# A change to a kernel

A Trainium2 kernel in Tile. Each change is traced through the code before it is run; then its result is given, and at the end why.

## The inputs

The reference program's inputs, by name, type and shape:

~~~text
x: float32 [8, 256, 256]
ctx_1024: float32 [8, 77, 256]
fside_BxS2_0: float32 [8, 77]
mask_BxS2_bk0: bool [8, 77]
g_xattn: float32 [4]
g_ffn: float32 [4]
L0_xattn_Wq: float32 [256, 256]
L0_xattn_bq: float32 [256]
L0_xattn_Wk: float32 [256, 256]
L0_xattn_bk: float32 [256]
L0_xattn_Wv: float32 [256, 256]
L0_xattn_bv: float32 [256]
L0_ffn_gate_w: float32 [8, 256]
L0_ffn_gate_bias: float32 [8]
L0_ffn_w1: float32 [8, 256, 256]
L0_ffn_w3: float32 [8, 256, 256]
L0_ffn_w2: float32 [8, 256, 256]
L0_ffn_sw1: float32 [512, 256]
L0_ffn_sw3: float32 [512, 256]
L0_ffn_sw2: float32 [256, 512]
L1_xattn_Wq: float32 [256, 256]
L1_xattn_Wk: float32 [256, 256]
L1_xattn_Wv: float32 [256, 256]
L1_xattn_Wo: float32 [256, 256]
L1_ffn_centroids: float32 [8, 256]
L1_ffn_ln_g: float32 [8, 256]
L1_ffn_ln_b: float32 [8, 256]
L1_ffn_w1: float32 [8, 256, 1024]
L1_ffn_b1: float32 [8, 1024]
L1_ffn_w2: float32 [8, 1024, 256]
L1_ffn_b2: float32 [8, 256]
L2_xattn_ln_x_g: float32 [256]
L2_xattn_ln_x_b: float32 [256]
L2_xattn_ln_l_g: float32 [256]
L2_xattn_ln_l_b: float32 [256]
L2_xattn_q_gamma: float32 [64]
L2_xattn_k_gamma: float32 [64]
L2_xattn_W_q: float32 [256, 256]
L2_xattn_W_kv: float32 [256, 512]
L2_xattn_W_out: float32 [256, 256]
L2_xattn_b_out: float32 [256]
L2_ffn_Ws1: float32 [256, 128]
L2_ffn_Ws2: float32 [128, 256]
L2_ffn_W1: float32 [8, 256, 128]
L2_ffn_W2: float32 [8, 128, 256]
L2_ffn_Wr: float32 [256, 8]
L3_xattn_Wq: float32 [256, 256]
L3_xattn_bq: float32 [256]
L3_xattn_Wkv: float32 [256, 512]
L3_xattn_bkv: float32 [512]
L3_xattn_Wp: float32 [256, 256]
L3_xattn_bp: float32 [256]
L3_ffn_Wg: float32 [256, 8]
L3_ffn_bg: float32 [8]
L3_ffn_We: float32 [8, 256, 256]
L3_ffn_be: float32 [8, 256]
~~~

## The kernel

This version passes the check below. Parts that the changes do not touch are left out, as marked.

~~~python
from contextlib import ExitStack
import concourse.bass as bass
import concourse.tile as tile
from concourse import mybir
from concourse.masks import make_identity
from concourse._compat import with_exitstack
F32 = mybir.dt.float32
AF = mybir.ActivationFunctionType
ALU = mybir.AluOpType
AX = mybir.AxisListType
P = 128
B, S, S2, D = 8, 256, 77, 256
NT = B * S // P
NB = 4
TB = NT // NB
E = 8
EPS = 1e-5
NEG = -3.0e38
COLS = {}
_n = 0
for _name, _w in (
    ("L0_bq", 2), ("L0_bk", 2), ("L1_b1", 64), ("L1_ln_g", 16), ("L1_ln_b", 16),
# ... lines 23 to 27 left out
NCOLS = _n
ROWS = {}
# ... lines 30 to 36 left out
NROWS = _n
def skewed(works):
    live = []
    works = iter(works)
    more = True
    while more or live:
        new = next(works, None) if more else None
        if new is None:
            more = False
        else:
            live.insert(0, new)
        for w in list(live):
            if next(w, "end") == "end":
                live.remove(w)
@with_exitstack
def tile_gated_blocks(ctx: ExitStack, tc: tile.TileContext, a, out):
    nc = tc.nc
    const = ctx.enter_context(tc.tile_pool(name="const", bufs=1))
    wpool = ctx.enter_context(tc.tile_pool(name="w", bufs=2))
    act = ctx.enter_context(tc.tile_pool(name="act", bufs=2))
    small = ctx.enter_context(tc.tile_pool(name="small", bufs=4))
    ps2 = ctx.enter_context(tc.tile_pool(name="ps2", bufs=2, space=bass.MemoryType.PSUM))
    ps1 = ctx.enter_context(tc.tile_pool(name="ps1", bufs=4, space=bass.MemoryType.PSUM))
    def two_banks(name):
        return ps2.tile([P, 2, 512], F32, tag="two", name=name)
    def one_bank(name):
        return ps1.tile([P, 512], F32, tag="one", name=name)
    x = [const.tile([P, D], F32, tag=f"x{t}", name=f"x{t}") for t in range(NT)]
    x_in = a["x"].rearrange("b (s p) d -> (b s) p d", p=P)
    x_out = out.rearrange("b (s p) d -> (b s) p d", p=P)
    rows = const.tile([P, NROWS], F32, tag="rows", name="rows")
    nc.sync.dma_start(out=rows, in_=a["rows"].partition_broadcast(P))
    for t in range(TB):
        nc.sync.dma_start(out=x[t], in_=x_in[t])
    cols = const.tile([P, NCOLS], F32, tag="cols", name="cols")
    nc.sync.dma_start(out=cols, in_=a["cols"])
    ctxT = const.tile([P, 2, B * S2], F32, tag="ctxT", name="ctxT")
    nc.sync.dma_start(out=ctxT, in_=a["ctxT"])
    def load_attn_weights(layer):
        w = wpool.tile([P, 2, 1024], F32, tag="wattn", bufs=1, name=f"wattn{layer}")
        src = a[f"wattn{layer}"]
        nc.sync.dma_start(out=w[:, :, : src.shape[2]], in_=src)
        return w
    wattn0 = load_attn_weights(0)
    for t in range(TB, NT):
        nc.sync.dma_start(out=x[t], in_=x_in[t])
    gatew = const.tile([P, 4, 2, E], F32, tag="gatew", name="gatew")
    nc.sync.dma_start(out=gatew, in_=a["gatew"])
    ebias = const.tile([E, 2, D], F32, tag="ebias", name="ebias")
    nc.sync.dma_start(out=ebias, in_=a["ebias"])
    ident = const.tile([P, P], F32, tag="ident", name="ident")
    make_identity(nc, ident)
    eps = const.tile([P, 1], F32, tag="eps", name="eps")
    nc.gpsimd.memset(eps, EPS)
    desc = const.tile([P, 1, E], F32, tag="desc", name="desc")
    for e in range(E):
        nc.gpsimd.memset(desc[:, :, e : e + 1], float(E - e))
    head8 = const.tile([P, 8], F32, tag="head8", name="head8")
    nc.gpsimd.memset(head8, 1.0)
    nc.gpsimd.affine_select(
        out=head8, in_=head8, compare_op=ALU.is_ge, fill=0.0, base=0,
        pattern=[[-16, 8]], channel_multiplier=1,
    )
    nc.gpsimd.affine_select(
        out=head8, in_=head8, compare_op=ALU.is_ge, fill=0.0, base=15,
        pattern=[[16, 8]], channel_multiplier=-1,
    )
    head4 = const.tile([P, 4], F32, tag="head4", name="head4")
    nc.gpsimd.tensor_tensor(head4, head8[:, 0:4], head8[:, 4:8], ALU.add)
    def col(name, i=0, n=P):
        return cols[:n, COLS[name] + i : COLS[name] + i + 1]
    def row(name, n=P):
        lo, hi = ROWS[name]
        return rows[:n, lo:hi]
    th = const.tile([P, 8], F32, tag="th", name="th")
    nc.scalar.activation(th, row("g"), AF.Tanh)
    def add_scaled(t, y, scale):
        nc.vector.scalar_tensor_tensor(x[t], y, scale, x[t], ALU.mult, ALU.add)
    def normalize(src, dst, n, np_=P, name=""):
        mv = small.tile([P, 8, 2], F32, tag="mv", name=f"mv{name}")
        for j in range(n):
            st = small.tile([P, 6], F32, tag="st", name=f"st{name}_{j}")
            nc.vector.bn_stats(st[:np_], src(j))
            nc.vector.bn_aggr(mv[:np_, j, :], st[:np_])
        sd = small.tile([P, 8], F32, tag="sd", name=f"sd{name}")
        nc.scalar.activation(sd[:np_, :n], mv[:np_, :n, 1], AF.Sqrt, bias=eps[:np_])
        rs = small.tile([P, 8], F32, tag="rs", name=f"rs{name}")
        nc.vector.reciprocal(rs[:np_, :n], sd[:np_, :n])
        for j in range(n):
            nc.vector.tensor_scalar(
                dst(j), src(j), mv[:np_, j, 0:1], rs[:np_, j : j + 1], ALU.subtract, ALU.mult
            )
    def norm_block(blk, name):
        xn = act.tile([P, TB, D], F32, tag="xn", name=f"xn_{name}_{blk}")
        normalize(lambda j: x[blk * TB + j], lambda j: xn[:, j, :], TB, name=f"{name}_{blk}")
        return xn
    def transposed(src, name):
        pt = two_banks(f"pt_{name}")
        for c in range(2):
            for j in range(TB):
                nc.tensor.transpose(
                    pt[:, c, j * P : (j + 1) * P], src[:, j, c * P : (c + 1) * P], ident
                )
        return pt
    def to_features(xn, name):
        pt = transposed(xn, name)
        xT = act.tile([P, 2, 512], F32, tag="xT", bufs=6, name=f"xT_{name}")
        nc.scalar.copy(xT[:, 0, :], pt[:, 0, :])
        nc.vector.tensor_copy(xT[:, 1, :], pt[:, 1, :])
        return xT
    def context_keys(w, bias, name):
        kT = act.tile([P, 2, B * S2], F32, tag="kT", bufs=1, name=f"kT_{name}")
# ... lines 149 to 166 left out
    def context_values(w, bias, heads, name):
        hd = D // heads
        v = act.tile([S2, B, heads, hd + 1], F32, tag="v", bufs=1, name=f"v_{name}")
# ... lines 170 to 188 left out
    def queries(w, xT, finish, name):
        qT = act.tile([P, 2, 512], F32, tag="features", bufs=3, name=f"qT_{name}")
        pq = two_banks(f"pq_{name}")
        for c in range(2):
            for dc in range(2):
                nc.tensor.matmul(
                    pq[:, c, :], w[:, dc, c * P : (c + 1) * P], xT[:, dc, :],
                    start=(dc == 0), stop=(dc == 1),
                )
            finish(qT[:, c, :], pq[:, c, :], c)
        return qT
    def project_out(t, av, heads, w, gate, name):
        hd = D // heads
        avv = av[:, : heads * (hd + 1)].rearrange("p (h d) -> p h d", d=hd + 1)
        rec = small.tile([P, 16, 1], F32, tag="rec", name=f"rec_{name}_{t}")
        nc.vector.reciprocal(rec[:, :heads, :], avv[:, :, hd : hd + 1])
        o = act.tile([P, D], F32, tag="o", name=f"o_{name}_{t}")
# ... lines 206 to 215 left out
        oT = act.tile([P, 2, P], F32, tag="oT", name=f"oT_{name}_{t}")
        nc.scalar.copy(oT.rearrange("p c q -> p (c q)"), po[:, :D])
        yield
        py = one_bank(f"py_{name}_{t}")
# ... lines 220 to 224 left out
    def attention0():
        w = wattn0
        gate = th[:, 0:1]
        kT = context_keys(w, "L0_bk", "L0")
        v = context_values(w, "L0_bv", 1, "L0")
        def work(b, qT):
            q0 = (b % 2) * 2
            ps = one_bank(f"s_L0_{b}")
            psv = ps[:, : 2 * S2].rearrange("p (j k) -> p j k", k=S2)
            for j in range(2):
                for c in range(2):
                    nc.tensor.matmul(
                        psv[:, j, :],
                        qT[:, c, (q0 + j) * P : (q0 + j + 1) * P],
                        kT[:, c, b * S2 : (b + 1) * S2],
                        start=(c == 0),
                        stop=(c == 1),
                    )
            m = small.tile([P, 16, 1], F32, tag="m", name=f"m_L0_{b}")
            nc.vector.tensor_reduce(m[:, :2, :], psv, AX.X, ALU.max)
            sp = act.tile([P, 16, S2], F32, tag="sp", name=f"sp_L0_{b}")
            nc.vector.tensor_tensor(
                sp[:, :2, :], psv, m[:, :2, :].to_broadcast([P, 2, S2]), ALU.subtract
            )
            yield
            pt = one_bank(f"spt_L0_{b}")
            for j in range(2):
                nc.tensor.transpose(pt[:S2, j * P : (j + 1) * P], sp[:, j, :], ident)
            pT = act.tile([S2, 2 * P], F32, tag="h", name=f"pT_L0_{b}")
            nc.scalar.activation(pT, pt[:S2, : 2 * P], AF.Exp)
            yield
            for j in range(2):
                t = 2 * b + j
                av = one_bank(f"av_L0_{t}")
                nc.tensor.matmul(
                    av[:, : D + 1], pT[:, j * P : (j + 1) * P], v[:, b, 0, :], start=True, stop=True
                )
                rec = small.tile([P, 1], F32, tag="rec0", name=f"rec_L0_{t}")
                nc.vector.reciprocal(rec, av[:, D : D + 1])
                nc.vector.tensor_scalar(rec, rec, gate, None, ALU.mult)
                add_scaled(t, av[:, :D], rec)
        def works():
            for blk in range(NB):
                xT = to_features(norm_block(blk, "A0"), f"A0_{blk}")
                qT = queries(
                    w, xT,
                    lambda o, i, c: nc.vector.tensor_scalar(o, i, col("L0_bq", c), None, ALU.add),
                    f"L0_{blk}",
                )
                for b in (2 * blk, 2 * blk + 1):
                    yield work(b, qT)
        skewed(works())
    def attention16(layer, w, gate, kbias, vbias, q_finish, key_bias, out_bias):
        L = f"L{layer}"
        kT = context_keys(w, kbias, L)
        v = context_values(w, vbias, 16, L)
        def block_keys(b):
            kd = act.tile([P, 2, 4, S2], F32, tag="kd", name=f"kd_{L}_{b}")
            for c in range(2):
                nc.gpsimd.tensor_tensor(
                    kd[:, c],
                    kT[:, c : c + 1, b * S2 : (b + 1) * S2].to_broadcast([P, 4, S2]),
                    head4.unsqueeze(2).to_broadcast([P, 4, S2]),
                    ALU.mult,
                )
            return kd
        def work(t, qT, kd):
            b, j = t // 2, t % TB
            sp = act.tile([P, 16, S2], F32, tag="sp", name=f"sp_{L}_{t}")
            m = small.tile([P, 16, 1], F32, tag="m", name=f"m_{L}_{t}")
            for c in range(2):
                ps = two_banks(f"s_{L}_{t}_{c}")
                for h in range(2):
                    nc.tensor.matmul(
                        ps[:, h, : 4 * S2],
                        qT[h * 64 : (h + 1) * 64, c, j * P : (j + 1) * P],
                        kd[h * 64 : (h + 1) * 64, c].rearrange("p h k -> p (h k)"),
                        start=True,
                        stop=True,
                    )
                psv = ps[:, :, : 4 * S2].rearrange("p a (h k) -> p a h k", k=S2)
                spc = sp[:, 8 * c : 8 * c + 8, :]
                spv = spc.rearrange("p (a h) k -> p a h k", a=2)
                mc = m[:, 8 * c : 8 * c + 8, :]
                if key_bias is None:
                    nc.vector.tensor_reduce(
                        mc.rearrange("p (a h) k -> p a h k", a=2), psv, AX.X, ALU.max
                    )
                    for h in range(2):
                        nc.vector.tensor_tensor(
                            spv[:, h], psv[:, h],
                            mc[:, 4 * h : 4 * h + 4, :].to_broadcast([P, 4, S2]), ALU.subtract,
                        )
                else:
                    kb = row(key_bias)[:, b * S2 : (b + 1) * S2].unsqueeze(1)
                    for h in range(2):
                        nc.vector.tensor_tensor(
                            spv[:, h], psv[:, h], kb.to_broadcast([P, 4, S2]), ALU.add
                        )
                    nc.vector.tensor_reduce(mc, spc, AX.X, ALU.max)
                    nc.gpsimd.tensor_tensor(spc, spc, mc.to_broadcast([P, 8, S2]), ALU.subtract)
            yield
            pT = act.tile([S2, 16, P], F32, tag="h", name=f"pT_{L}_{t}")
            for g in range(4):
                pt = one_bank(f"spt_{L}_{t}_{g}")
                for i in range(4):
                    nc.tensor.transpose(pt[:S2, i * P : (i + 1) * P], sp[:, 4 * g + i, :], ident)
                nc.scalar.activation(
                    pT[:, 4 * g : 4 * g + 4, :].rearrange("p h q -> p (h q)"), pt[:S2, :], AF.Exp
                )
            yield
            av = one_bank(f"av_{L}_{t}")
            for h in range(16):
                nc.tensor.matmul(
                    av[:, h * 17 : (h + 1) * 17], pT[:, h, :], v[:, b, h, :], start=True, stop=True
                )
            yield from project_out(t, av, 16, w, gate, L)
        def works():
            for blk in range(NB):
                xn = norm_block(blk, f"A{layer}")
                if out_bias is not None:
                    for t in range(blk * TB, (blk + 1) * TB):
                        nc.gpsimd.tensor_tensor(x[t], x[t], out_bias, ALU.add)
                qT = queries(w, to_features(xn, f"A{layer}_{blk}"), q_finish, f"{L}_{blk}")
                for t in range(blk * TB, (blk + 1) * TB):
                    if t % 2 == 0:
                        kd = block_keys(t // 2)
                    yield work(t, qT, kd)
        skewed(works())
    def rms_scales(ss, np_, n, name):
        nc.scalar.activation(ss[:np_, :n], ss[:np_, :n], AF.Sqrt, scale=1.0 / 64.0)
        nc.vector.tensor_scalar(ss[:np_, :n], ss[:np_, :n], 1e-8, None, ALU.max)
        nc.vector.reciprocal(ss[:np_, :n], ss[:np_, :n])
    def attention2(w):
        gate = th[:, 2:3]
        half = B * S2 // 2
        kept = const.tile([P, B, S2], mybir.dt.uint8, tag="kept", name="kept")
# ... lines 362 to 364 left out
        away = const.tile([P, B, S2], F32, tag="away", name="away")
        nc.vector.tensor_scalar(away, kept, 1.0, -NEG, ALU.subtract, ALU.mult)
        bout = const.tile([P, D], F32, tag="bout", name="bout2")
        nc.vector.tensor_scalar(bout, row("L2_bout"), gate, None, ALU.mult)
        cx = act.tile([S2, B, D], F32, tag="h", name="cx")
        nc.sync.dma_start(out=cx, in_=a["ctx"])
        normalize(lambda b: cx[:, b, :], lambda b: cx[:, b, :], B, S2, "cx")
        cxT = act.tile([P, 2, B * S2], F32, tag="kT", bufs=1, name="cxT")
# ... lines 373 to 384 left out
        vc = act.tile([S2, B, 4, 65], F32, tag="v", bufs=1, name="vc")
        nc.gpsimd.memset(vc[:, :, :, 64:65], 1.0)
        ssc = small.tile([P, 32], F32, tag="ss", name="ssc")
        for b in range(B):
# ... lines 389 to 396 left out
            sq = act.tile([P, 512], F32, tag="sq", name=f"sq_cx_{b}")
# ... lines 398 to 407 left out
        kcT = act.tile([P, 2, B * S2], F32, tag="kT", bufs=1, name="kcT")
# ... lines 409 to 420 left out
        def work(t, qT, kT, vl):
            b, j = t // 2, t % TB
            j0 = (b % 2) * 2
            sp = act.tile([P, 4, S2 + S], F32, tag="sp", name=f"sp_L2_{t}")
            m = small.tile([P, 16, 1], F32, tag="m", name=f"m_L2_{t}")
            for c in range(2):
                ps = two_banks(f"s_L2_{t}_{c}")
                for h in range(2):
                    q = qT[h * 64 : (h + 1) * 64, c, j * P : (j + 1) * P]
                    nc.tensor.matmul(
                        ps[:, h, :S2], q, kcT[h * 64 : (h + 1) * 64, c, b * S2 : (b + 1) * S2],
                        start=True, stop=True,
                    )
                    nc.tensor.matmul(
                        ps[:, h, S2 : S2 + S], q,
                        kT[h * 64 : (h + 1) * 64, c, j0 * P : (j0 + 2) * P],
                        start=True, stop=True,
                    )
                nc.vector.tensor_tensor(
                    ps[:, :, :S2], ps[:, :, :S2], away[:, b : b + 1, :].to_broadcast([P, 2, S2]),
                    ALU.add,
                )
                mc = m[:, 2 * c : 2 * c + 2, :]
                nc.vector.tensor_reduce(mc, ps[:, :, : S2 + S], AX.X, ALU.max)
                nc.vector.tensor_tensor(
                    sp[:, 2 * c : 2 * c + 2, :], ps[:, :, : S2 + S],
                    mc.to_broadcast([P, 2, S2 + S]), ALU.subtract,
                )
            yield
            pT = act.tile([P, 3, 4, P], F32, tag="h", name=f"pT_L2_{t}")
            chunks = ((0, S2), (S2, P), (S2 + P, P))
            for ck, (k0, kn) in enumerate(chunks):
                pt = one_bank(f"spt_L2_{t}_{ck}")
                for h in range(4):
                    nc.tensor.transpose(
                        pt[:kn, h * P : (h + 1) * P], sp[:, h, k0 : k0 + kn], ident
                    )
                nc.scalar.activation(
                    pT[:kn, ck].rearrange("p h q -> p (h q)"), pt[:kn, :], AF.Exp
                )
            yield
            av = one_bank(f"av_L2_{t}")
            for h in range(4):
                for ck, (k0, kn) in enumerate(chunks):
                    nc.tensor.matmul(
                        av[:, h * 65 : (h + 1) * 65],
                        pT[:kn, ck, h, :],
                        vc[:, b, h, :] if ck == 0 else vl[:, j0 + ck - 1, h, :],
                        start=(ck == 0),
                        stop=(ck == 2),
                    )
            yield from project_out(t, av, 4, w, gate, "L2")
        def works():
            for blk in range(NB):
                xn = norm_block(blk, "A2")
                normalize(lambda j: xn[:, j, :], lambda j: xn[:, j, :], TB, name=f"B2_{blk}")
                for t in range(blk * TB, (blk + 1) * TB):
                    nc.gpsimd.tensor_tensor(x[t], x[t], bout, ALU.add)
                pt = transposed(xn, f"A2_{blk}")
                lnT = act.tile([P, 2, 512], F32, tag="xT", bufs=6, name=f"lnT_{blk}")
                for c in range(2):
                    nc.vector.tensor_scalar(
                        lnT[:, c, :], pt[:, c, :], col("L2_lg", c), col("L2_lb", c),
                        ALU.mult, ALU.add,
                    )
                qk = act.tile([P, TB, 512], F32, tag="h", name=f"qk_{blk}")
                vl = act.tile([P, TB, 4, 65], F32, tag="vl", name=f"vl_{blk}")
                nc.gpsimd.memset(vl[:, :, :, 64:65], 1.0)
                ss = small.tile([P, 32], F32, tag="ss", name=f"ss_{blk}")
                for j in range(TB):
                    pq = two_banks(f"pq_L2_{blk}_{j}")
                    for dc in range(2):
                        nc.tensor.matmul(
                            pq[:, 0, :], lnT[:, dc, j * P : (j + 1) * P], w[:, dc, 0:512],
                            start=(dc == 0), stop=(dc == 1),
                        )
                    for dc in range(2):
                        nc.tensor.matmul(
                            pq[:, 1, :D], lnT[:, dc, j * P : (j + 1) * P], w[:, dc, 512:768],
                            start=(dc == 0), stop=(dc == 1),
                        )
                    nc.vector.tensor_copy(qk[:, j, :], pq[:, 0, :])
                    sq = act.tile([P, 512], F32, tag="sq", name=f"sq_{blk}_{j}")
                    nc.scalar.activation(sq, pq[:, 0, :], AF.Square)
                    nc.scalar.copy(
                        vl[:, j, :, :64], pq[:, 1, :D].rearrange("p (h d) -> p h d", d=64)
                    )
                    nc.vector.tensor_reduce(
                        ss[:, 8 * j : 8 * j + 8], sq.rearrange("p (h d) -> p h d", d=64),
                        AX.X, ALU.add,
                    )
                rms_scales(ss, P, 32, f"{blk}")
                qkv = qk.rearrange("p j (h d) -> p (j h) d", d=64)
                nc.vector.tensor_tensor(
                    qkv, qkv, ss.unsqueeze(2).to_broadcast([P, 32, 64]), ALU.mult
                )
                qT = act.tile([P, 2, 512], F32, tag="features", bufs=3, name=f"qT_L2_{blk}")
                kT = act.tile([P, 2, 512], F32, tag="features", bufs=3, name=f"kT_L2_{blk}")
                pt = transposed(qk[:, :, 0:D], f"q2_{blk}")
                for c in range(2):
                    nc.vector.tensor_scalar(
                        qT[:, c, :], pt[:, c, :], col("L2_qg"), 0.125, ALU.mult, ALU.mult
                    )
                pt = transposed(qk[:, :, D : 2 * D], f"k2_{blk}")
                for c in range(2):
                    nc.scalar.activation(kT[:, c, :], pt[:, c, :], AF.Copy, scale=col("L2_kg"))
                for t in range(blk * TB, (blk + 1) * TB):
                    yield work(t, qT, kT, vl)
        skewed(works())
    def routing_logits(layer, xTs):
        pg = one_bank(f"pg_{layer}")
        pgv = pg[:, : NT * E].rearrange("p (t e) -> p t e", e=E)
# ... lines 533 to 542 left out
    def rt(name, n=E):
        return small.tile([P, NT, n], F32, tag=f"route{n}", bufs=10 if n == E else 8, name=name)
    def over_experts(v):
        return v.to_broadcast([P, NT, E])
    def first_best(s, name):
        best = rt(f"best_{name}", 1)
        nc.vector.tensor_reduce(best, s, AX.X, ALU.max)
        hot = rt(f"hot_{name}")
        nc.vector.tensor_tensor(hot, s, over_experts(best), ALU.is_equal)
        nc.vector.tensor_tensor(hot, hot, desc.to_broadcast([P, NT, E]), ALU.mult)
        place = rt(f"place_{name}", 1)
        nc.vector.tensor_reduce(place, hot, AX.X, ALU.max)
        nc.vector.tensor_tensor(hot, hot, over_experts(place), ALU.is_equal)
        return best, hot
    def two_best(s, name):
        best1, hot1 = first_best(s, f"{name}_1")
        rest = rt(f"rest_{name}")
        nc.vector.scalar_tensor_tensor(rest, hot1, NEG, s, ALU.mult, ALU.add)
        best2, hot2 = first_best(rest, f"{name}_2")
        return best1, hot1, best2, hot2
    def softmax8(s, name):
        m = rt(f"sm_m_{name}", 1)
        nc.vector.tensor_reduce(m, s, AX.X, ALU.max)
        p = rt(f"sm_{name}")
        nc.vector.tensor_tensor(p, s, over_experts(m), ALU.subtract)
        nc.scalar.activation(p, p, AF.Exp)
        z = rt(f"sm_z_{name}", 1)
        nc.vector.tensor_reduce(z, p, AX.X, ALU.add)
        nc.vector.reciprocal(z, z)
        nc.vector.tensor_tensor(p, p, over_experts(z), ALU.mult)
        return p
    def gates_tile(layer):
        return const.tile([P, NT, E], F32, tag=f"gates{layer}", name=f"gates{layer}")
    def add_expert_bias(gates, which, name):
        for blk in range(NB):
            pt = one_bank(f"pgt_{name}_{blk}")
            for j in range(TB):
                nc.tensor.transpose(
                    pt[:E, j * P : (j + 1) * P], gates[:, blk * TB + j, :], ident
                )
            gT = act.tile([E, 512], F32, tag="features", bufs=3, name=f"gT_{name}_{blk}")
            nc.scalar.copy(gT, pt[:E, :])
            for j in range(TB):
                t = blk * TB + j
                pb = one_bank(f"pb_{name}_{t}")
                nc.tensor.matmul(
                    pb[:, :D], gT[:, j * P : (j + 1) * P], ebias[:, which, :], start=True, stop=True
                )
                nc.vector.tensor_tensor(x[t], pb[:, :D], x[t], ALU.add)
    def expert_weights(name, src):
        w = wpool.tile([P, 4096], F32, tag="wexp", name=name)
        n = src.shape[1]
        nc.sync.dma_start(out=w[:, :n], in_=src)
        return w
    def down(blk, hT, nf, w2, gate, name):
        for j in range(TB):
            t = blk * TB + j
            py = one_bank(f"py_{name}_{t}")
            for f in range(nf):
                nc.tensor.matmul(
                    py[:, :D], hT[:, f, j * P : (j + 1) * P], w2[:, f, :],
                    start=(f == 0), stop=(f == nf - 1),
                )
            add_scaled(t, py[:, :D], gate(t))
    def experts0():
        tg = th[:, 4:5]
        xTs = [to_features(norm_block(blk, "F0"), f"F0_{blk}") for blk in range(NB)]
# ... lines 610 to 614 left out
        _, hot1, _, hot2 = two_best(picked, "F0")
        nc.vector.tensor_tensor(hot1, hot1, hot2, ALU.add)
        gates = gates_tile(0)
        nc.vector.tensor_tensor(gates, hot1, scores, ALU.mult)
        nc.vector.tensor_scalar(gates, gates, tg, None, ALU.mult)
        def work(e, blk, w, nf):
            name = f"F0_{e}_{blk}"
            n = nf * P
            w1 = w[:, : 2 * n].rearrange("p (c f) -> p c f", c=2)
            w3 = w[:, 2 * n : 4 * n].rearrange("p (c f) -> p c f", c=2)
            w2 = w[:, 4 * n : 6 * n].rearrange("p (f d) -> p f d", d=D)
            hT = act.tile([P, 8, 512], F32, tag="h", name=f"hT_{name}")
            for f in range(nf):
                pu = two_banks(f"pu_{name}_{f}")
                for i, wi in enumerate((w1, w3)):
                    for dc in range(2):
                        nc.tensor.matmul(
                            pu[:, i, :], wi[:, dc, f * P : (f + 1) * P], xTs[blk][:, dc, :],
                            start=(dc == 0), stop=(dc == 1),
                        )
                nc.scalar.activation(hT[:, f, :], pu[:, 0, :], AF.Silu)
                nc.vector.tensor_tensor(hT[:, f, :], hT[:, f, :], pu[:, 1, :], ALU.mult)
            yield
            gate = (lambda t: tg) if e == E else (lambda t: gates[:, t, e : e + 1])
            down(blk, hT, nf, w2, gate, name)
        def works():
            w = expert_weights("w0_s", a["w0s"])
            for blk in range(NB):
                yield work(E, blk, w, 4)
            for e in range(E):
                w = expert_weights(f"w0_{e}", a["w0"][e])
                for blk in range(NB):
                    yield work(e, blk, w, 2)
        skewed(works())
    def experts1():
        tg = th[:, 5:6]
        xTs, nTs = [], []
        for blk in range(NB):
            xf = norm_block(blk, "F1")
            for j in range(TB):
                add_scaled(blk * TB + j, xf[:, j, :], tg)
            xTs.append(to_features(xf, f"F1_{blk}"))
            if blk == 0:
                pg = one_bank("pg_1")
                pgv = pg[:, : NT * E].rearrange("p (t e) -> p t e", e=E)
            for j in range(TB):
                for dc in range(2):
                    nc.tensor.matmul(
                        pgv[:, blk * TB + j, :],
                        xTs[blk][:, dc, j * P : (j + 1) * P],
                        gatew[:, 1, dc, :],
                        start=(dc == 0),
                        stop=(dc == 1),
                    )
            normalize(lambda j: xf[:, j, :], lambda j: xf[:, j, :], TB, name=f"G1_{blk}")
            nTs.append(to_features(xf, f"G1_{blk}"))
        best, hot = first_best(pgv, "F1")
        nc.scalar.activation(best, best, AF.Sigmoid)
        nc.vector.tensor_scalar(best, best, tg, None, ALU.mult)
        gates = gates_tile(1)
        nc.vector.tensor_tensor(gates, hot, over_experts(best), ALU.mult)
        add_expert_bias(gates, 0, "F1")
        def work(e, blk, w):
            name = f"F1_{e}_{blk}"
            w1 = w[:, :2048].rearrange("p (c f) -> p c f", c=2)
            w2 = w[:, 2048:].rearrange("p (f d) -> p f d", d=D)
            xl = act.tile([P, 2, 512], F32, tag="features", bufs=3, name=f"xl_{name}")
            for c in range(2):
                nc.vector.tensor_scalar(
                    xl[:, c, :], nTs[blk][:, c, :],
                    col("L1_ln_g", 2 * e + c), col("L1_ln_b", 2 * e + c), ALU.mult, ALU.add,
                )
            hT = act.tile([P, 8, 512], F32, tag="h", name=f"hT_{name}")
            for f in range(8):
                if f % 2 == 0:
                    pu = two_banks(f"pu_{name}_{f}")
                for dc in range(2):
                    nc.tensor.matmul(
                        pu[:, f % 2, :], w1[:, dc, f * P : (f + 1) * P], xl[:, dc, :],
                        start=(dc == 0), stop=(dc == 1),
                    )
                nc.scalar.activation(
                    hT[:, f, :], pu[:, f % 2, :], AF.Relu, bias=col("L1_b1", 8 * e + f)
                )
            yield
            down(blk, hT, 8, w2, lambda t: gates[:, t, e : e + 1], name)
        def works():
            for e in range(E):
                w = expert_weights(f"w1_{e}", a["w1"][e])
                for blk in range(NB):
                    yield work(e, blk, w)
        skewed(works())
    def experts2():
        tg = th[:, 6:7]
        w1t = expert_weights("w2_up", a["w2u"])
        w2t = expert_weights("w2_down", a["w2d"])
        w1 = w1t[:, : 2 * 9 * P].rearrange("p (c f) -> p c f", c=2)
        w2 = w2t[:, : 9 * D].rearrange("p (f d) -> p f d", d=D)
        xTs = [to_features(norm_block(blk, "F2"), f"F2_{blk}") for blk in range(NB)]
        logits = rt("logits2")
        nc.vector.tensor_copy(logits, routing_logits(2, xTs))
        best1, hot1, best2, hot2 = two_best(logits, "F2")
        ratio = rt("ratio2", 1)
        nc.vector.tensor_tensor(ratio, best2, best1, ALU.subtract)
        nc.scalar.activation(ratio, ratio, AF.Exp)
        p1 = rt("p1_2", 1)
        nc.vector.tensor_scalar(p1, ratio, 1.0, None, ALU.add)
        nc.vector.reciprocal(p1, p1)
        nc.vector.tensor_tensor(ratio, ratio, p1, ALU.mult)
        nc.vector.tensor_tensor(hot1, hot1, over_experts(p1), ALU.mult)
        nc.vector.tensor_tensor(hot2, hot2, over_experts(ratio), ALU.mult)
        nc.vector.tensor_tensor(hot1, hot1, hot2, ALU.add)
        gates = gates_tile(2)
        nc.vector.tensor_scalar(gates, hot1, 1.0, tg, ALU.is_ge, ALU.mult)
        def work(blk, experts, name):
            hT = act.tile([P, 8, 512], F32, tag="h", name=f"hT_{name}")
            for i, e in enumerate(experts):
                if i % 2 == 0:
                    pu = two_banks(f"pu_{name}_{i}")
                for dc in range(2):
                    nc.tensor.matmul(
                        pu[:, i % 2, :], w1[:, dc, e * P : (e + 1) * P], xTs[blk][:, dc, :],
                        start=(dc == 0), stop=(dc == 1),
                    )
                r = act.tile([P, 512], F32, tag="sq", name=f"r_{name}_{i}")
                nc.vector.tensor_scalar(r, pu[:, i % 2, :], 0.0, None, ALU.max)
                nc.scalar.activation(hT[:, i, :], r, AF.Square)
            yield
            for i, e in enumerate(experts):
                gate = (lambda t: tg) if e == E else (lambda t: gates[:, t, e : e + 1])
                down(blk, hT[:, i : i + 1, :], 1, w2[:, e : e + 1, :], gate, f"{name}_{i}")
        def works():
            for blk in range(NB):
                yield work(blk, (8, 0, 1, 2, 3), f"F2_{blk}a")
                yield work(blk, (4, 5, 6, 7), f"F2_{blk}b")
        skewed(works())
    def experts3():
        tg = th[:, 7:8]
        w = expert_weights("w3", a["w3"])
        wv = w.rearrange("p (c o) -> p c o", c=2)
        xTs = [to_features(norm_block(blk, "F3"), f"F3_{blk}") for blk in range(NB)]
        logits = rt("logits3")
        nc.vector.tensor_tensor(
            logits, routing_logits(3, xTs),
            row("L3_bg").unsqueeze(1).to_broadcast([P, NT, E]), ALU.add,
        )
        p = softmax8(logits, "F3")
        _, hot1, _, hot2 = two_best(p, "F3")
        nc.vector.tensor_tensor(hot1, hot1, hot2, ALU.add)
        gates = gates_tile(3)
        nc.vector.tensor_tensor(gates, hot1, p, ALU.mult)
        z = rt("z3", 1)
        nc.vector.tensor_reduce(z, gates, AX.X, ALU.add)
        nc.vector.reciprocal(z, z)
        nc.vector.tensor_scalar(z, z, tg, None, ALU.mult)
        nc.vector.tensor_tensor(gates, gates, over_experts(z), ALU.mult)
        add_expert_bias(gates, 1, "F3")
        for t in range(NT):
            for e in range(0, E, 2):
                py = one_bank(f"py_F3_{t}_{e}")
                for dc in range(2):
                    nc.tensor.matmul(
                        py,
                        xTs[t // TB][:, dc, (t % TB) * P : (t % TB + 1) * P],
                        wv[:, dc, e * D : (e + 2) * D],
                        start=(dc == 0),
                        stop=(dc == 1),
                    )
                for i in range(2):
                    add_scaled(t, py[:, i * D : (i + 1) * D], gates[:, t, e + i : e + i + 1])
            nc.sync.dma_start(out=x_out[t], in_=x[t])
    attention0()
    wattn1 = load_attn_weights(1)
    experts0()
    attention16(
        1, wattn1, th[:, 1:2], None, None,
        lambda o, i, c: nc.scalar.mul(o, i, 0.25), "fside", None,
    )
    wattn2 = load_attn_weights(2)
    experts1()
    attention2(wattn2)
    wattn3 = load_attn_weights(3)
    experts2()
    bp = const.tile([P, D], F32, tag="bout", name="bout3")
    nc.vector.tensor_scalar(bp, row("L3_bp"), th[:, 3:4], None, ALU.mult)
    attention16(
        3, wattn3, th[:, 3:4], "L3_bk", "L3_bv",
        lambda o, i, c: nc.vector.tensor_scalar(o, i, col("L3_bq", c), 0.25, ALU.add, ALU.mult),
        None, bp,
    )
    experts3()
def _layout(i):
    import numpy as np
    def split(w):
        return w.reshape(-1, P, w.shape[-1]).transpose(1, 0, 2)
    def flat(*ws):
        return np.concatenate([split(w).reshape(P, -1) for w in ws], axis=1)
    def features(v):
        return v.reshape(-1, P).T
    def twice(v):
        return np.concatenate([v, v]).reshape(P, 1)
    a = {}
    a["x"] = i["x"]
    ctx = i["ctx_1024"]
# ... lines 819 to 823 left out
    for layer, ws in enumerate(
        (
# ... lines 826 to 828 left out
            (
                i["L3_xattn_Wq"], kv[:, :, 0].reshape(D, D), kv[:, :, 1].reshape(D, D),
                i["L3_xattn_Wp"],
            ),
        )
    ):
        a[f"wattn{layer}"] = split(np.concatenate(ws, axis=1))
    a["gatew"] = np.stack(
        [
            split(w)
# ... lines 839 to 841 left out
        ],
        axis=1,
    )
    a["ebias"] = np.stack([i["L1_ffn_b2"], i["L3_ffn_be"]], axis=1)
    a["w0"] = np.stack(
        [
            flat(i["L0_ffn_w1"][e].T, i["L0_ffn_w3"][e].T, i["L0_ffn_w2"][e].T)
# ... lines 849 to 851 left out
    a["w0s"] = flat(i["L0_ffn_sw1"].T, i["L0_ffn_sw3"].T, i["L0_ffn_sw2"].T)
    a["w1"] = np.stack([flat(i["L1_ffn_w1"][e], i["L1_ffn_w2"][e]) for e in range(E)])
    up = np.concatenate([*i["L2_ffn_W1"], i["L2_ffn_Ws1"]], axis=1)
    a["w2u"] = flat(up)
    a["w2d"] = flat(np.concatenate([*i["L2_ffn_W2"], i["L2_ffn_Ws2"]], axis=0))
    a["w3"] = flat(np.concatenate([w.T for w in i["L3_ffn_We"]], axis=1))
    cols = {
        "L0_bq": features(i["L0_xattn_bq"]),
        "L0_bk": features(i["L0_xattn_bk"]),
        "L1_b1": features(i["L1_ffn_b1"]),
        "L1_ln_g": features(i["L1_ffn_ln_g"]),
        "L1_ln_b": features(i["L1_ffn_ln_b"]),
        "L2_xg": features(i["L2_xattn_ln_x_g"]),
        "L2_xb": features(i["L2_xattn_ln_x_b"]),
        "L2_lg": features(i["L2_xattn_ln_l_g"]),
        "L2_lb": features(i["L2_xattn_ln_l_b"]),
        "L2_qg": twice(i["L2_xattn_q_gamma"]),
        "L2_kg": twice(i["L2_xattn_k_gamma"]),
        "L3_bq": features(i["L3_xattn_bq"]),
        "L3_bk": features(bkv[:, 0].reshape(-1)),
    }
    a["cols"] = np.concatenate([cols[n] for n in COLS], axis=1)
# ... lines 874 to 885 left out
def kernel(**inputs):
# ... lines 887 to 893 left out
    args = {
        n: nc.dram_tensor(
# ... lines 896 to 899 left out
    out = nc.dram_tensor("out_0_dram", (B, S, D), F32, kind="ExternalOutput").ap()
# ... lines 901 to 905 left out
~~~

## The check

Each version is built for the chip and then run in the instruction-level simulator with its race detector on. The run must end, and the outputs must be finite and agree with the reference within bounds. A version can fail by a data race, a semaphore race, a deadlock, NaN or inf, wrong values, a read of memory that it has not written, or a refusal by the build. The simulator fills memory that was never written with NaN and refuses most reads of bytes that still belong to an earlier tile. Tile gives a tile its slot at its first write; tiles of one tag take their slots in the order in which the code first writes them, while other ready work may be reordered; a deadlock over slots is found when the kernel is built. The race detector takes semaphore waits and drains, with what follows from them, as order. Queue order serves between TensorE's matmuls and transposes, except in the row-tile case below; on another engine it does not order a compute instruction's write after an earlier compute instruction's read, whatever the distance. It also counts as data races, when nothing orders them, two engines on one PSUM bank and 32-partition quadrant, reads included; two matmuls from different row tiles of one tiling mode into one bank and quadrant; and two Pool instructions in which different Q7 cores both read or both write the same 16 partitions, the cores being counted from each operand's start partition. A wait on an engine's compute instruction covers its earlier compute instructions. Most reads of SBUF or PSUM bytes last written under another tensor's name are refused, padding included.

## Change 1, to the kernel above

~~~diff
--- before.py
+++ after.py
@@ -16,6 +16,9 @@
 E = 8
 EPS = 1e-5
 NEG = -3.0e38
+CAP = 384
+SLOTS = E * CAP
+FAR = 16384.0
 COLS = {}
 _n = 0
 for _name, _w in (
@@ -82,7 +85,7 @@
         nc.sync.dma_start(out=x[t], in_=x_in[t])
     gatew = const.tile([P, 4, 2, E], F32, tag="gatew", name="gatew")
     nc.sync.dma_start(out=gatew, in_=a["gatew"])
-    ebias = const.tile([E, 2, D], F32, tag="ebias", name="ebias")
+    ebias = const.tile([E, D], F32, tag="ebias", name="ebias")
     nc.sync.dma_start(out=ebias, in_=a["ebias"])
     ident = const.tile([P, P], F32, tag="ident", name="ident")
     make_identity(nc, ident)
@@ -103,6 +106,32 @@
     )
     head4 = const.tile([P, 4], F32, tag="head4", name="head4")
     nc.gpsimd.tensor_tensor(head4, head8[:, 0:4], head8[:, 4:8], ALU.add)
+    BF16 = mybir.dt.bfloat16
+    I32 = mybir.dt.int32
+    ones_f = const.tile([P, P], F32, tag="ones_f", name="ones_f")
+    nc.gpsimd.memset(ones_f, 1.0)
+    ones = const.tile([P, P], BF16, tag="ones", name="ones")
+    nc.gpsimd.tensor_copy(ones, ones_f)
+    nc.gpsimd.affine_select(
+        out=ones_f, in_=ones_f, compare_op=ALU.is_ge, fill=0.0, base=-1,
+        pattern=[[1, P]], channel_multiplier=-1,
+    )
+    before = const.tile([P, P], BF16, tag="before", name="before")
+    nc.gpsimd.tensor_copy(before, ones_f)
+    first_place = const.tile([P, 1, E], F32, tag="first_place", name="first_place")
+    for e in range(E):
+        nc.gpsimd.memset(first_place[:, :, e : e + 1], float(e * CAP))
+    dram = ctx.enter_context(tc.tile_pool(name="dram", bufs=1, space=bass.MemoryType.DRAM))
+    sorted_in = dram.tile([SLOTS, D], F32, tag="sorted_in", name="sorted_in")
+    sorted_out = dram.tile([SLOTS + 1, D], F32, tag="sorted_out", name="sorted_out")
+    plain_in = dram.tile([NT * P, D], F32, tag="plain_in", name="plain_in")
+    zeros = const.tile([P, 1, D], F32, tag="zeros", name="zeros")
+    nc.gpsimd.memset(zeros, 0.0)
+    nc.gpsimd.dma_start(
+        out=sorted_in.rearrange("(n p) d -> p n d", p=P),
+        in_=zeros.to_broadcast([P, SLOTS // P, D]),
+    )
+    nc.gpsimd.dma_start(out=sorted_out[SLOTS : SLOTS + 1, :], in_=zeros[:1, 0, :])
     def col(name, i=0, n=P):
         return cols[:n, COLS[name] + i : COLS[name] + i + 1]
     def row(name, n=P):
@@ -573,7 +602,7 @@
         return p
     def gates_tile(layer):
         return const.tile([P, NT, E], F32, tag=f"gates{layer}", name=f"gates{layer}")
-    def add_expert_bias(gates, which, name):
+    def add_expert_bias(gates, name):
         for blk in range(NB):
             pt = one_bank(f"pgt_{name}_{blk}")
             for j in range(TB):
@@ -586,7 +615,7 @@
                 t = blk * TB + j
                 pb = one_bank(f"pb_{name}_{t}")
                 nc.tensor.matmul(
-                    pb[:, :D], gT[:, j * P : (j + 1) * P], ebias[:, which, :], start=True, stop=True
+                    pb[:, :D], gT[:, j * P : (j + 1) * P], ebias, start=True, stop=True
                 )
                 nc.vector.tensor_tensor(x[t], pb[:, :D], x[t], ALU.add)
     def expert_weights(name, src):
@@ -648,62 +677,188 @@
         skewed(works())
     def experts1():
         tg = th[:, 5:6]
-        xTs, nTs = [], []
+        b2rows = act.tile([P, E, D], F32, tag="v", bufs=1, name="b2rows")
+        nc.sync.dma_start(
+            out=b2rows.rearrange("p e d -> p (e d)"), in_=a["b2"].partition_broadcast(P)
+        )
+        def rb(name, n=E, dtype=F32):
+            return small.tile([P, TB, n], dtype, tag=f"rb{n}_{dtype}", bufs=6, name=name)
+        gate = const.tile([P, NT, 1], F32, tag="gate1", name="gate1")
+        place = const.tile([P, NT, 1], I32, tag="place1", name="place1")
+        source = const.tile([P, NT, 1], I32, tag="source1", name="source1")
+        hots = const.tile([P, NT, E], F32, tag="gates1", name="hots1")
+        seen = const.tile([P, NT + 1, E], BF16, tag="seen1", name="seen1")
+        nc.gpsimd.memset(seen[:, 0:1, :], 0.0)
         for blk in range(NB):
+            t0, t1 = blk * TB, (blk + 1) * TB
             xf = norm_block(blk, "F1")
             for j in range(TB):
-                add_scaled(blk * TB + j, xf[:, j, :], tg)
-            xTs.append(to_features(xf, f"F1_{blk}"))
-            if blk == 0:
-                pg = one_bank("pg_1")
-                pgv = pg[:, : NT * E].rearrange("p (t e) -> p t e", e=E)
+                add_scaled(t0 + j, xf[:, j, :], tg)
+            xT = to_features(xf, f"F1_{blk}")
+            pg = one_bank(f"pg_1_{blk}")
+            pgv = pg[:, : TB * E].rearrange("p (t e) -> p t e", e=E)
             for j in range(TB):
                 for dc in range(2):
                     nc.tensor.matmul(
-                        pgv[:, blk * TB + j, :],
-                        xTs[blk][:, dc, j * P : (j + 1) * P],
-                        gatew[:, 1, dc, :],
-                        start=(dc == 0),
-                        stop=(dc == 1),
-                    )
+                        pgv[:, j, :], xT[:, dc, j * P : (j + 1) * P], gatew[:, 1, dc, :],
+                        start=(dc == 0), stop=(dc == 1),
+                    )
+            best = rb(f"best1_{blk}", 1)
+            nc.vector.tensor_reduce(best, pgv, AX.X, ALU.max)
+            hot = hots[:, t0:t1, :]
+            nc.vector.tensor_tensor(hot, pgv, best.to_broadcast([P, TB, E]), ALU.is_equal)
+            nc.vector.tensor_tensor(hot, hot, desc.to_broadcast([P, TB, E]), ALU.mult)
+            top = rb(f"top1_{blk}", 1)
+            nc.vector.tensor_reduce(top, hot, AX.X, ALU.max)
+            nc.vector.tensor_tensor(hot, hot, top.to_broadcast([P, TB, E]), ALU.is_equal)
+            nc.scalar.activation(gate[:, t0:t1, :], best, AF.Sigmoid)
+            nc.vector.tensor_scalar(gate[:, t0:t1, :], gate[:, t0:t1, :], tg, None, ALU.mult)
+            hot16 = rb(f"hot16_{blk}", E, BF16)
+            nc.vector.tensor_copy(hot16, hot)
+            for t in range(t0, t1):
+                nc.vector.tensor_tensor(
+                    seen[:, t + 1, :], seen[:, t, :], hot16[:, t - t0, :], ALU.add
+                )
+            pp = one_bank(f"pp_1_{blk}")
+            ppv = pp[:, : TB * E].rearrange("p (t e) -> p t e", e=E)
+            nc.tensor.matmul(
+                pp[:, : TB * E], before, hot16.rearrange("p t e -> p (t e)"), start=True, stop=False
+            )
+            nc.tensor.matmul(
+                pp[:, : TB * E], ones, seen[:, t0:t1, :].rearrange("p t e -> p (t e)"),
+                start=False, stop=True,
+            )
+            at = rb(f"at_{blk}")
+            nc.vector.tensor_scalar(at, ppv, float(CAP), FAR, ALU.is_ge, ALU.mult)
+            nc.vector.tensor_tensor(at, at, ppv, ALU.add)
+            nc.vector.tensor_tensor(at, at, first_place.to_broadcast([P, TB, E]), ALU.add)
+            nc.vector.tensor_tensor(at, at, hot, ALU.mult)
+            own = rb(f"own_{blk}", 1)
+            nc.vector.tensor_reduce(own, at, AX.X, ALU.add)
+            nc.vector.tensor_copy(place[:, t0:t1, :], own)
+            nc.vector.tensor_scalar(source[:, t0:t1, :], own, float(SLOTS), None, ALU.min)
+            nc.vector.tensor_scalar(own, own, float(SLOTS), None, ALU.is_ge)
+            nc.vector.tensor_tensor(own, own, gate[:, t0:t1, :], ALU.mult)
+            nc.vector.tensor_tensor(hot, hot, own.to_broadcast([P, TB, E]), ALU.mult)
             normalize(lambda j: xf[:, j, :], lambda j: xf[:, j, :], TB, name=f"G1_{blk}")
-            nTs.append(to_features(xf, f"G1_{blk}"))
-        best, hot = first_best(pgv, "F1")
-        nc.scalar.activation(best, best, AF.Sigmoid)
-        nc.vector.tensor_scalar(best, best, tg, None, ALU.mult)
-        gates = gates_tile(1)
-        nc.vector.tensor_tensor(gates, hot, over_experts(best), ALU.mult)
-        add_expert_bias(gates, 0, "F1")
-        def work(e, blk, w):
-            name = f"F1_{e}_{blk}"
-            w1 = w[:, :2048].rearrange("p (c f) -> p c f", c=2)
-            w2 = w[:, 2048:].rearrange("p (f d) -> p f d", d=D)
-            xl = act.tile([P, 2, 512], F32, tag="features", bufs=3, name=f"xl_{name}")
-            for c in range(2):
-                nc.vector.tensor_scalar(
-                    xl[:, c, :], nTs[blk][:, c, :],
-                    col("L1_ln_g", 2 * e + c), col("L1_ln_b", 2 * e + c), ALU.mult, ALU.add,
-                )
+            for j in range(TB):
+                nc.gpsimd.indirect_dma_start(
+                    out=sorted_in, in_=xf[:, j, :],
+                    out_offset=bass.IndirectOffsetOnAxis(ap=place[:, t0 + j, :], axis=0),
+                    in_offset=None,
+                    bounds_check=SLOTS - 1, oob_is_err=False,
+                )
+            nc.sync.dma_start(
+                out=plain_in[t0 * P : t1 * P, :].rearrange("(j p) d -> p j d", p=P), in_=xf
+            )
+        pc = one_bank("pc_1")
+        nc.tensor.matmul(pc[:, :E], ones, seen[:, NT, :], start=True, stop=True)
+        most = small.tile([P, 1], F32, tag="most", name="most")
+        nc.vector.tensor_reduce(most, pc[:, :E], AX.X, ALU.max)
+        beyond = const.tile([P, 1], I32, tag="beyond", name="beyond")
+        nc.vector.tensor_scalar(beyond, most, float(CAP), None, ALU.is_gt)
+        weights = {}
+        def load(e):
+            weights[e] = expert_weights(f"w1_{e}", a["w1"][e])
+        def parts(w):
+            return (
+                w[:, :2048].rearrange("p (c f) -> p c f", c=2),
+                w[:, 2048:].rearrange("p (f d) -> p f d", d=D),
+            )
+        def up(e, w1, xl, n, name):
             hT = act.tile([P, 8, 512], F32, tag="h", name=f"hT_{name}")
             for f in range(8):
                 if f % 2 == 0:
                     pu = two_banks(f"pu_{name}_{f}")
                 for dc in range(2):
                     nc.tensor.matmul(
-                        pu[:, f % 2, :], w1[:, dc, f * P : (f + 1) * P], xl[:, dc, :],
+                        pu[:, f % 2, :n], w1[:, dc, f * P : (f + 1) * P], xl[:, dc, :n],
                         start=(dc == 0), stop=(dc == 1),
                     )
                 nc.scalar.activation(
-                    hT[:, f, :], pu[:, f % 2, :], AF.Relu, bias=col("L1_b1", 8 * e + f)
-                )
+                    hT[:, f, :n], pu[:, f % 2, :n], AF.Relu, bias=col("L1_b1", 8 * e + f)
+                )
+            return hT
+        def scaled(e, pt, n, name):
+            xl = act.tile([P, 2, 512], F32, tag="features", bufs=3, name=f"xl_{name}")
+            for c in range(2):
+                nc.vector.tensor_scalar(
+                    xl[:, c, :n], pt[:, c, :n],
+                    col("L1_ln_g", 2 * e + c), col("L1_ln_b", 2 * e + c), ALU.mult, ALU.add,
+                )
+            return xl
+        def leftovers():
+            for blk in range(NB):
+                xs = act.tile([P, TB, D], F32, tag="xn", name=f"xs_all_{blk}")
+                nc.sync.dma_start(
+                    out=xs,
+                    in_=plain_in[blk * TB * P : (blk + 1) * TB * P, :].rearrange(
+                        "(j p) d -> p j d", p=P
+                    ),
+                )
+                xT = to_features(xs, f"all_{blk}")
+                for e in range(E):
+                    name = f"all_{e}_{blk}"
+                    w1, w2 = parts(expert_weights(f"w1_{name}", a["w1"][e]))
+                    hT = up(e, w1, scaled(e, xT, 512, name), 512, name)
+                    for j in range(TB):
+                        t = blk * TB + j
+                        py = one_bank(f"py_{name}_{t}")
+                        for f in range(8):
+                            nc.tensor.matmul(
+                                py[:, :D], hT[:, f, j * P : (j + 1) * P], w2[:, f, :],
+                                start=(f == 0), stop=(f == 7),
+                            )
+                        y = act.tile([P, D], F32, tag="o", name=f"y_{name}_{t}")
+                        nc.vector.tensor_tensor(y, py[:, :D], b2rows[:, e, :], ALU.add)
+                        add_scaled(t, y, hots[:, t, e : e + 1])
+        load(0)
+        load(1)
+        flag = nc.values_load(beyond[0:1, 0:1], min_val=0, max_val=1)
+        with tc.If(flag > 0):
+            leftovers()
+        nt = CAP // P
+        def work(e):
+            name = f"F1_{e}"
+            if e not in weights:
+                load(e)
+            w1, w2 = parts(weights[e])
+            xs = act.tile([P, nt, D], F32, tag="xT", bufs=6, name=f"xs_{name}")
+            nc.sync.dma_start(
+                out=xs,
+                in_=sorted_in[e * CAP : (e + 1) * CAP, :].rearrange("(j p) d -> p j d", p=P),
+            )
+            pt = two_banks(f"pt_{name}")
+            for c in range(2):
+                for j in range(nt):
+                    nc.tensor.transpose(
+                        pt[:, c, j * P : (j + 1) * P], xs[:, j, c * P : (c + 1) * P], ident
+                    )
+            xl = scaled(e, pt, CAP, name)
             yield
-            down(blk, hT, 8, w2, lambda t: gates[:, t, e : e + 1], name)
-        def works():
-            for e in range(E):
-                w = expert_weights(f"w1_{e}", a["w1"][e])
-                for blk in range(NB):
-                    yield work(e, blk, w)
-        skewed(works())
+            hT = up(e, w1, xl, CAP, name)
+            yield
+            ys = act.tile([P, nt, D], F32, tag="xn", name=f"ys_{name}")
+            for j in range(nt):
+                py = one_bank(f"py_{name}_{j}")
+                for f in range(8):
+                    nc.tensor.matmul(
+                        py[:, :D], hT[:, f, j * P : (j + 1) * P], w2[:, f, :],
+                        start=(f == 0), stop=(f == 7),
+                    )
+                nc.vector.tensor_tensor(ys[:, j, :], py[:, :D], b2rows[:, e, :], ALU.add)
+            nc.sync.dma_start(
+                out=sorted_out[e * CAP : (e + 1) * CAP, :].rearrange("(j p) d -> p j d", p=P),
+                in_=ys,
+            )
+        skewed(work(e) for e in range(E))
+        for t in range(NT):
+            yt = act.tile([P, D], F32, tag="o", name=f"yt_{t}")
+            nc.gpsimd.indirect_dma_start(
+                out=yt, out_offset=None, in_=sorted_out,
+                in_offset=bass.IndirectOffsetOnAxis(ap=source[:, t, :], axis=0),
+            )
+            add_scaled(t, yt, gate[:, t, :])
     def experts2():
         tg = th[:, 6:7]
         w1t = expert_weights("w2_up", a["w2u"])
@@ -768,7 +923,7 @@
         nc.vector.reciprocal(z, z)
         nc.vector.tensor_scalar(z, z, tg, None, ALU.mult)
         nc.vector.tensor_tensor(gates, gates, over_experts(z), ALU.mult)
-        add_expert_bias(gates, 1, "F3")
+        add_expert_bias(gates, "F3")
         for t in range(NT):
             for e in range(0, E, 2):
                 py = one_bank(f"py_F3_{t}_{e}")
@@ -842,7 +997,7 @@
         ],
         axis=1,
     )
-    a["ebias"] = np.stack([i["L1_ffn_b2"], i["L3_ffn_be"]], axis=1)
+    a["ebias"] = i["L3_ffn_be"]
     a["w0"] = np.stack(
         [
             flat(i["L0_ffn_w1"][e].T, i["L0_ffn_w3"][e].T, i["L0_ffn_w2"][e].T)
@@ -852,6 +1007,7 @@
     a["w0s"] = flat(i["L0_ffn_sw1"].T, i["L0_ffn_sw3"].T, i["L0_ffn_sw2"].T)
     a["w1"] = np.stack([flat(i["L1_ffn_w1"][e], i["L1_ffn_w2"][e]) for e in range(E)])
     up = np.concatenate([*i["L2_ffn_W1"], i["L2_ffn_Ws1"]], axis=1)
+    a["b2"] = i["L1_ffn_b2"].reshape(-1)
     a["w2u"] = flat(up)
     a["w2d"] = flat(np.concatenate([*i["L2_ffn_W2"], i["L2_ffn_Ws2"]], axis=0))
     a["w3"] = flat(np.concatenate([w.T for w in i["L3_ffn_We"]], axis=1))
~~~

### Trace

1. Diff, in order.
 - Constants `CAP`=384, `SLOTS`=3072, `FAR`=16384.
 - `ebias` shrinks to [8, 256], with its load, matmul operand and host array.
 - New const tiles `ones_f`, `ones`, `before`, `first_place`, `zeros`; DRAM tiles `sorted_in` [3072, 256], `sorted_out` [3073, 256], `plain_in` [2048, 256]; two Pool-queue zero fills.
 - `experts1` rewritten: `b2rows` (tag "v"), `rb` tags, `gate`, `place`, `source`, `hots` (tag "gates1"), `seen`, ranks in a one-bank tile, row scatter, `plain_in` stores, `beyond`.
 - `load(0)`, `load(1)` on tag "wexp", then `values_load` and `tc.If` around `leftovers()`, then per-expert `work(e)` and a gather.
 - `_layout` adds `a["b2"]`.

2. Masks. `affine_select` keeps i - p - 1 >= 0, so `before[k, m]` is 1 for k < m. The matmul then gives row m the number of earlier rows in its tile with the same expert. Row 0 gets 0 and row 127 counts rows 0..126. `ones` is copied from `ones_f` before the select rewrites it; Tile records that write after read.

3. Ranks. `seen[:, 0]` is 0 and `seen[:, t+1]` adds `hot16` of tile t, so each partition holds at most 16, exact in bf16. For blk 0 the second matmul reads `seen[:, 0:4]`, for blk 3 `seen[:, 12:16]`. All are written earlier in that trip or a previous one. `start=True` then `start=False` cover the same 32 columns of one bank, so the second adds. No other group is open there. PSUM sums are fp32 and stay at or below 2048.

4. Is a place ever out of range in the scatter? With rank 5 and expert 7, `at` = 5 + 2688 = 2693. With rank 384 and expert 0, `at` = 16384 + 384 = 16768, above `bounds_check=SLOTS - 1`, and `oob_is_err=False` drops it. `source` takes min(16768, 3072) = 3072, the zero row. Kept places within one expert are distinct, so no destination repeats. That matters because the Trainium skill's DMA page says a repeated scatter index keeps only one writer's data.

5. Who writes what the gather reads? Rows 0..3071 of `sorted_out` come from eight stores of 384 rows and row 3072 from `zeros[:1, 0, :]`. `sorted_in` is filled by 24 blocks of 128 rows before any scatter. `plain_in` gets 512 rows per block, four times. All are Tile tiles, so the orders are recorded. The gather writes all of `yt` before `add_scaled`.

6. Operands. `tensor_tensor(hot, pgv, ...)` has one PSUM input, and so has the add of `at` and `ppv`. Pool touches no PSUM. Both rank matmul operands are bf16. `pu[:, f % 2, :n]` with n=384 stays in one bank. `xs`, [128, 3, 256], is 3072 B in a 4096 B slot. `b2rows` is 8192 B, less than the 8704 B of the 16-head `v`.

7. Space. New bytes per partition: 512 + 256 + 256 + 32 + 1024 for masks and zeros; 64·3 + 272 + 4 in `experts1`; 768 + 96 + 384 for `rb`; 16 for `most`. That is 3812, less 1024 from `ebias`: 2788 B before padding. The printed tags are already large, about 202 KB with `rows` and `cols` left aside, but `NROWS` rests on left-out lines, so a total cannot be formed. This stays an open risk.

8. Slots of "rb" tags: `best`, `top` and `own` make three per block on six slots, and all are read within their trip. `xf` (tag "xn", 2 slots) is released after four scatters and one store, none of which waits for later code. No cycle there.

9. Tag "wexp". `wpool` has `bufs=2` and `expert_weights` gives no other count. By `experts1` the layer 0 weights have had their last reads. The order in code is then:
 - `load(0)`: `w1_0` is written by DMA, slot A.
 - `load(1)`: `w1_1` is written by DMA, slot B.
 - `with tc.If(flag > 0): leftovers()`, whose first trip calls `expert_weights(f"w1_{name}", a["w1"][e])` with name `all_0_0`: a third tile of the tag.
 - `skewed(work(e) for e in range(E))`: `work(0)` takes `weights[0]`, its `up` reads w1 and its down matmuls read w2.
 Does anything release slot A or B before the third tile's first write? The only readers of `w1_0` are the matmuls of `work(0)`, and of `w1_1` those of `work(1)`. Both lie after the If.

10. Could the scheduler hoist `work(0)` above the If to free slot A? Its `up` needs `pu_F1_0_0` (tag "two") and `hT_F1_0` (tag "h"). Tiles of one tag are first written in code order, and the tiles `pu_all_...` and `hT_all_...` inside `leftovers` precede them. Those come from matmuls that read `w1_all_0_0`, which has no slot. The If is also scheduled as a unit. So `w1_all_0_0` waits for the release of `w1_0`; that waits for `work(0)`, which waits for the If body, which contains the write of `w1_all_0_0`. The cycle closes.

11. Does it matter that no expert may exceed 384 tokens in the data? The slot is assigned while the block is scheduled at build, whatever `flag` will be at run time. The branch not being taken does not remove the tile from the tag's queue.

12. Remaining places. Within `leftovers` alone two slots would rotate over 32 weight tiles, each released by its down matmuls. In `work`, `load(2)` follows the start of `work(0)` and `work(1)`, and their reads come in later stages without needing `w1_2` first: at the third turn `work(2)` only issues its DMA, and `work(0)`'s down matmuls do not depend on it. The "wexp" order is sound there. `hots` enters the leftover path as gate times the overflow flag, consistent with step 4.

13. Weighing. The numeric path, scatter and gather hold up. Space is uncertain because of left-out widths. The certain fault is the preload of two expert weights into a two-slot tag held across an If whose body needs a third slot. It holds on every schedule and should be reported while the kernel is built, as a deadlock over slots.

Verdict before the run: it deadlocks (chance of passing: 4 in 100).

### Result

The version deadlocked.

~~~text
DeadlockException: Deadlock detected!
Tile bout3_9762 (needed by I-9763, InstTensorScalarPtr from kernel.py::954) is waiting for a slot of tag 'bout' of pool 'const' (bufs=1); all of that tag's slots are held by bout2_7229.
Tile vl_2_8125 (needed by I-8126, InstMemset from kernel.py::517) is waiting for a slot of tag 'vl' of pool 'act' (bufs=2); all of that tag's slots are held by vl_0_7443, vl_1_7742.
Tile vc_7291 (needed by I-7292, InstMemset from kernel.py::415) is waiting for a slot of tag 'v' of pool 'act' (bufs=1); all of that tag's slots are held by b2rows_3392.
Tile wattn3_8915 (needed by I-8916, InstDMACopy from kernel.py::81) is waiting for a slot of tag 'wattn' of pool 'w' (bufs=1); all of that tag's slots are held by wattn2_3390.
Tile w1_all_0_0_3883 (needed by I-3868, BassTileConditionalBlock from kernel.py::818) is waiting for a slot of tag 'wexp' of pool 'w' (bufs=2); all of that tag's slots are held by w1_0_3850, w1_1_3852.
If the tiles on a line above must be live at the same time, raise bufs= for their tag or give some of them another tag.
  line 1057, in kernel: with _tile.TileContext(nc) as tc:
~~~

## Trying a fix

Steps 9 and 10 found this fault: `w1_all_0_0_3883`, needed by the conditional block, waits while `w1_0_3850` and `w1_1_3852` hold both slots of 'wexp'. The first write of either preload must follow the If. The `bout3`, `vl_2`, `vc` and `wattn3` lines are work queued behind it.

~~~diff
--- before.py
+++ after.py
@@ -813,9 +813,9 @@
                         nc.vector.tensor_tensor(y, py[:, :D], b2rows[:, e, :], ALU.add)
                         add_scaled(t, y, hots[:, t, e : e + 1])
-        load(0)
-        load(1)
         flag = nc.values_load(beyond[0:1, 0:1], min_val=0, max_val=1)
         with tc.If(flag > 0):
             leftovers()
+        load(0)
+        load(1)
         nt = CAP // P
         def work(e):
~~~

The layer 0 expert weights are finished before the If, so its 32 weight tiles can rotate over two slots, and `load(0)` and `load(1)` follow their releases. `load(2)` then needs only the down matmuls of `work(0)`. No tile or byte is added. What remains is what the deadlock may have hidden: the first run of the conditional block, the scatter and the gather. A pass is more likely than not. Chance of passing: 76 in 100.

The patched version passed the check.

The pass confirms the cause and shows that nothing it hid fails this check; it does not show that `leftovers()` executed, and the patched version was not run on a chip. The patch cures the fault and gives up the two loads ahead of the If. "The first write of either preload must follow the If" is too strict. A separate tag inside `leftovers` would break the cycle too, but a slot of its own adds 16384 B per partition; on top of step 7's 202 KB and 2788 B that passes the roughly 208 KiB which the Trainium skill's SBUF page gives as usable (not run).

## Why change 1 failed

Deciding rule, from the check's text and the message: a slot is freed only after its tile's last access, tiles of one tag are first written in code order, and the If is scheduled as one unit. The runtime value of `flag` plays no part. Before the change no conditional block stood between an expert's load and its reads, so older weights could always be finished and released.

On a chip. The build stops while the instructions are being ordered, so no program exists and nothing reaches a chip.

The trace in hindsight. The trace's verdict was right. Step 9 decided it, and step 10 closed the cycle.

Step 12 is false in "`work(2)` only issues its DMA": its first part also loads `xs`, does 2·3 = 6 transposes and writes `xl`. Its conclusion stands, since none of these reads `w1_2`.

Step 3 is false in "All are written earlier in that trip or a previous one": `seen[:, 0:1, :]` comes from the memset before the loop.

The new bytes in step 7 recount to 3812, and 2788 net. Its open doubt about space, which rested on left-out widths, is settled by the patched version, which keeps these tiles and still fits. That pass also bears out the conclusions of steps 2 to 6 for this check's data.

To carry over. When a change preloads tiles ahead of a Tile `If` and reads them after it, count the slots of each tag used inside the block against the tiles still held across it, even if the branch is never taken at run time.
